# A change to a kernel

A Trainium2 kernel in raw Bass. Each change is traced through the code before it is run; then its result is given, and at the end why.

## The inputs

From the reference program:

~~~python
kernel_name = 'mk_prb_d1_jaxref_r8_5cb91b'
~~~

The reference program's inputs, by name, type and shape:

~~~text
L0_attn_x: float32 [16, 256, 128]
L0_attn_Wq: float32 [128, 128]
L0_attn_bq: float32 [128]
L0_attn_Wk: float32 [128, 128]
L0_attn_bk: float32 [128]
L0_attn_Wv: float32 [128, 128]
L0_attn_bv: float32 [128]
L0_attn_Wo: float32 [128, 128]
L0_attn_bo: float32 [128]
L0_attn_rel_k: float32 [257, 8]
L0_attn_rel_v: float32 [257, 8]
L0_ffn_W1: float32 [512, 128]
L0_ffn_b1: float32 [512]
L0_ffn_W2: float32 [128, 512]
L0_ffn_b2: float32 [128]
~~~

## The kernel

This version passes the check below. Parts that the changes do not touch are left out, as marked.

~~~python
import math
from contextlib import ExitStack
import numpy as np
import concourse.bass as bass
from concourse import mybir
F32 = mybir.dt.float32
F16 = mybir.dt.float16
BF16 = mybir.dt.bfloat16
ALU = mybir.AluOpType
ACT = mybir.ActivationFunctionType
X_AXIS = mybir.AxisListType.X
B, S, D = 16, 256, 128
H = 16
HD = D // H
M = 128
NREL = 2 * M + 1
FF = 4 * D
P = 128
TOK = B * S
KH = S // P
FT = FF // P
G, HH = 4, 4
PARTS = 3
KR = PARTS * 32
QN = 32
NQB = S // QN
J, Q0 = 4, 8
BG = B // 8
UNITS = B
COLS = H * QN
CH = 4
NCH = TOK // (CH * P)
VD = HH * HD
VC = 2 * VD + 1
RC = 2 * HD + 1
QH = QN // 2
LO = COLS // 2
REL_PARTS = (4, 4, 4, 4, 5, 5, 6)
EW = 2 * S - 1 - 24
ESTART = EW - S
EWIN = S + Q0 - 1
PAD = S - 1 - M
NU = 2 * S - P
LN_EPS = 1e-5
Q_EPS = 1e-5
SCALE = 1.0 / math.sqrt(HD)
def wait(eng, sem, value):
    if isinstance(value, int) and value <= 0:
        return
    eng.wait_ge(sem, value)
def layer_kernel(nc, x, wqT, bq, wkT, bk, wvT, bv, woT, bo, rel_kT, rel_v, w1T, b1, w2T, b2, out):
    ctx = ExitStack()
    with ctx:
        def sb(name, shape, dt):
            return ctx.enter_context(nc.sbuf_tensor(name, shape, dt))
        def sem(name):
            return ctx.enter_context(nc.semaphore(name))
        q_dram = nc.dram_tensor("q_dram", (2, D, TOK), F16, kind="Internal").ap()
        relv_dram = nc.dram_tensor("relv_dram", (2 * S, HD), F32, kind="Internal").ap()
        y_dram = nc.dram_tensor("y_dram", (P, TOK // P, D), F32, kind="Internal").ap()
# ... lines 61 to 64 left out
        hmask = sb("hmask", [P, HH], F32)
        kst = sb("kst", [KR, G, TOK], F16)
        e4 = sb("e4", [KR, EW], F16)
        qbd = sb("qbd", [KR, 2, G, HH, J * 8 * Q0], F16)
        qrel = sb("qrel", [KR, 2, H, J, 8 * Q0], F16)
        v_sb = sb("v_sb", [P, TOK // P, G, VC], F16)
        gv = sb("gv", [P, NU, RC], F16)
        ewin = sb("ewin", [KR, EWIN], F16)
        gwin = sb("gwin", [P, KH, QN, RC], F16)
        attT = sb("attT", [P, B, S], F32)
        xr = sb("xr", [P, BG, S, HD], F32)
# ... lines 76 to 78 left out
        def carve(shape, dt=F32):
            n = int(np.prod(shape)) * (2 if dt == F16 else 4) // 4
            v = big[:, at[0]:at[0] + n]
            at[0] += n
            assert at[0] <= 2 * 8 * KH * COLS
            if dt == F16:
                v = v.bitcast(F16)
            if len(shape) == 1:
                return v
            names = " ".join("abcd"[:len(shape)])
            return v.rearrange(f"p ({names}) -> p {names}", **{c: n for c, n in zip("abcd", shape)})
        x_sb = carve([TOK // P, D])
        xn = carve([2, CH, D])
        xT = carve([2, CH * P])
        hid = carve([FT, CH * P])
        q_hi, q_lo = carve([TOK], F16), carve([TOK], F16)
        k_hi, k_lo = carve([TOK], F16), carve([TOK], F16)
        p32 = sb("p32", [P, 2, KH, COLS], F32)
        p32_flat = p32[:, :, :, :].rearrange("p s k c -> p (s k c)")
        w1_sb = p32_flat[:, 0:2 * FF].rearrange("p (w n) -> p w n", w=2)
        v32 = p32_flat[:, 2 * FF:2 * FF + CH * P]
        eraw = p32_flat[0:KR, 2 * FF + CH * P:2 * FF + CH * P + EW]
        gvraw = attT[:, :, :].rearrange("p b s -> p (b s)")[:, 0:NU * HD].rearrange("p (u d) -> p u d", d=HD)
        wqkv = xr[:, 0, :, :].rearrange("p s d -> p (s d)")[:, 0:3 * D].rearrange("p (w n) -> p w n", w=3)
        bvb = xr[:, 0, :, :].rearrange("p s d -> p (s d)")[:, 3 * D:4 * D]
        bobb = xr[:, 0, :, :].rearrange("p s d -> p (s d)")[:, 4 * D:5 * D]
        bo2b = xr[:, 0, :, :].rearrange("p s d -> p (s d)")[:, 5 * D:6 * D]
        onesf = xr[:, 0, :, :].rearrange("p s d -> p (s d)")[:, 6 * D:7 * D]
        bcol = sb("bcol", [P, 2 + FT], F32)
        rcol = sb("rcol", [KR, 2], F32)
        wabs = sb("wabs", [P, 2], F32)
        wdiv = sb("wdiv", [P, 2], F32)
        wthr = sb("wthr", [P, 4], F32)
        wneg = attT[:, :, :].rearrange("p b s -> p (b s)")[:, NU * HD:NU * HD + 2 * FF].rearrange("p (w n) -> p w n", w=2)
        vare = sb("vare", [P, 2, CH], F32)
        rstd = sb("rstd", [P, 2, CH], F32)
        neghalf = sb("neghalf", [P, CH], F32)
        s0 = sb("s0", [P, COLS], BF16)
        mx = sb("mx", [P, COLS], BF16)
# ... lines 118 to 122 left out
        obd_flat = obd[:, :, :, :, :].rearrange("p s g h d -> p (s g h d)")
        stats = obd_flat[:, 0:2 * CH * 6].rearrange("p (s t n) -> p s t n", s=2, t=CH)
        mv = obd_flat[:, 2 * CH * 6:2 * CH * 9].rearrange("p (s t n) -> p s t n", s=2, t=CH)
        obd2 = sb("obd2", [P, 2, 2, G, HH, HD], F16)
        rrden = sb("rrden", [P, QH], F32)
        rsum = sb("rsum", [P, QH, HD], F32)
        ps_s = ctx.enter_context(nc.psum_tensor("ps_s", [P, 2, KH, COLS], F32))
        ps_t = ctx.enter_context(nc.psum_tensor("ps_t", [P, 512], F32))
        ps_o = ctx.enter_context(nc.psum_tensor("ps_o", [P, 512], F32))
        ps_r = ctx.enter_context(nc.psum_tensor("ps_r", [P, 512], F32))
        ps_y = ctx.enter_context(nc.psum_tensor("ps_y", [P, 512], F32))
        q_out = [sem(f"q_out{i}") for i in range(BG)]
        build_first(nc, locals())
        build_main(nc, locals())
        build_last(nc, locals())
def build_first(nc, v):
    x, out = v["x"], v["out"]
    q_dram, relv_dram, y_dram = v["q_dram"], v["relv_dram"], v["y_dram"]
    v32 = v["v32"]
    x_sb, xn, xT, hid = v["x_sb"], v["xn"], v["xT"], v["hid"]
    q_hi, q_lo, k_hi, k_lo = v["q_hi"], v["q_lo"], v["k_hi"], v["k_lo"]
    kst, e4, v_sb, gv, gvraw, eraw = v["kst"], v["e4"], v["v_sb"], v["gv"], v["gvraw"], v["eraw"]
    wqkv, bvb, bobb, bo2b, onesf, bcol = v["wqkv"], v["bvb"], v["bobb"], v["bo2b"], v["onesf"], v["bcol"]
    wthr, wneg = v["wthr"], v["wneg"]
    w1_sb, wabs, wdiv, rcol = v["w1_sb"], v["wabs"], v["wdiv"], v["rcol"]
    stats, mv, vare, rstd, neghalf = v["stats"], v["mv"], v["vare"], v["rstd"], v["neghalf"]
    identf, identb, minus1, sel, hmask = v["identf"], v["identb"], v["minus1"], v["sel"], v["hmask"]
    ps_s, ps_t, ps_o, ps_r, ps_y = v["ps_s"], v["ps_t"], v["ps_o"], v["ps_r"], v["ps_y"]
    ps_f = ps_s[:, 1, 1, :]
    ctx = ExitStack()
    with ctx:
        def sem(name):
            return ctx.enter_context(nc.semaphore(name))
        w_in, ff_in, pad_in = sem("w_in"), sem("ff_in"), sem("pad_in")
        x_in = [sem(f"x_in{i}") for i in range(2)]
        relv_out, gv_in, pads_ready, e_in = sem("relv_out"), sem("gv_in"), sem("pads_ready"), sem("e_in")
        ones_ready, ident_ready, zero_ready = sem("ones_ready"), sem("ident_ready"), sem("zero_ready")
        dve_step = sem("dve_step")
        wabs_ready, gamma_ready, wq_ready = sem("wabs_ready"), sem("gamma_ready"), sem("wq_ready")
        var_ready, rstd_ready, xn_ready = sem("var_ready"), sem("rstd_ready"), sem("xn_ready")
        xnT_ready, xT_ready = sem("xnT_ready"), sem("xT_ready")
        q_ready, k_ready, v_ready = sem("q_ready"), sem("k_ready"), sem("v_ready")
        qhi_ready, khi_ready, qlo_ready, klo_ready = sem("qhi_ready"), sem("khi_ready"), sem("qlo_ready"), sem("klo_ready")
        v32_ready, v_copied, h_ready, hid_ready, f_ready, y_ready = sem("v32_ready"), sem("v_copied"), sem("h_ready"), sem("hid_ready"), sem("f_ready"), sem("y_ready")
        y_out = sem("y_out")
        kst_in = sem("kst_in")
        q_out = v["q_out"]
        block = ctx.enter_context(nc.Block())
        x_t = x.rearrange("b (h p) d -> p (b h) d", p=P)
        def loop(eng, body):
            body(0, False)
            with eng.Fori(1, NCH // 2 - 1) as i:
                body(i, False)
            body(NCH // 2 - 1, True)
        def tiles(i, p, n=CH):
            return bass.ds(i * (2 * n) + p * n, n)
        @block.sync
        def _(sp):
            half = TOK // P // 2
            sp.dma_start(x_sb[:, 0:half, :], x_t[:, 0:half, :]).then_inc(x_in[0], 16)
            sp.dma_start(wqkv[:, 0, :], v["wqT"]).then_inc(w_in, 16)
            sp.dma_start(wqkv[:, 1, :], v["wkT"]).then_inc(w_in, 16)
            sp.dma_start(wqkv[:, 2, :], v["wvT"]).then_inc(w_in, 16)
            sp.dma_start(bcol[:, 0:1], v["bq"].rearrange("(p o) -> p o", o=1)).then_inc(w_in, 16)
            sp.dma_start(bcol[:, 1:2], v["bk"].rearrange("(p o) -> p o", o=1)).then_inc(w_in, 16)
            with nc.allow_non_contiguous_dma(reason="512 bias values"):
                sp.dma_start(bcol[:, 2:2 + FT], v["b1"].rearrange("(t p) -> p t", p=P)).then_inc(w_in, 16)
            for t, src in ((bvb, "bv"), (bobb, "bo"), (bo2b, "b2")):
                sp.dma_start(t, v[src].rearrange("(o d) -> o d", o=1).to_broadcast([P, D])).then_inc(w_in, 16)
            sp.dma_start(x_sb[:, half:, :], x_t[:, half:, :]).then_inc(x_in[1], 16)
            sp.dma_start(relv_dram[0:PAD, :], v["rel_v"][0:1, :].to_broadcast([PAD, HD])).then_inc(relv_out, 16)
            sp.dma_start(relv_dram[PAD:PAD + NREL, :], v["rel_v"][:, :]).then_inc(relv_out, 16)
            sp.dma_start(relv_dram[PAD + NREL:2 * S, :],
                         v["rel_v"][NREL - 1:NREL, :].to_broadcast([2 * S - PAD - NREL, HD])).then_inc(relv_out, 16)
            sp.wait_ge(relv_out, 48)
            win = bass.AP(tensor=relv_dram.tensor, offset=0, ap=[[HD, P], [1, NU * HD]])
            sp.dma_start(gvraw.rearrange("p u d -> p (u d)"), win).then_inc(gv_in, 16)
            sp.wait_ge(pads_ready, 2)
            for s in range(PARTS):
                for j in range(J):
                    r0, c0 = 32 * s + HD * j, PAD - 24 + 8 * j
                    sp.dma_start(eraw[r0:r0 + HD, c0:c0 + NREL], v["rel_kT"]).then_inc(e_in, 16)
            def body(i, last):
                for p in range(2):
                    c = 2 * i + p
                    sp.wait_ge(klo_ready, c + 1)
                    for g in range(G):
                        for s, src in enumerate((k_hi, k_lo, k_hi)):
                            sp.dma_start(kst[32 * s:32 * s + 32, g, tiles(i, p, CH * P)],
                                         src[32 * g:32 * g + 32, tiles(i, p, CH * P)]).then_inc(kst_in, 16)
                    sp.wait_ge(y_ready, c + 1)
                    sp.dma_start(y_dram[:, tiles(i, p), :], x_sb[:, tiles(i, p), :]).then_inc(y_out, 16)
            loop(sp, body)
            sp.wait_ge(y_out, 16 * NCH)
            sp.wait_ge(kst_in, 16 * PARTS * G * NCH)
        @block.scalar
        def _(act):
            act.dma_start(w1_sb[:, 0, :], v["w1T"]).then_inc(ff_in, 16)
            act.dma_start(w1_sb[:, 1, :].rearrange("p (t n) -> p t n", t=FT),
                          v["w2T"].rearrange("(t p) n -> p t n", p=P)).then_inc(ff_in, 16)
            with nc.allow_non_contiguous_dma(reason="end rows of rel_k"):
                for r in range(KR // HD):
                    act.dma_start(rcol[HD * r:HD * r + HD, 0:1], v["rel_kT"][:, 0:1]).then_inc(pad_in, 16)
                    act.dma_start(rcol[HD * r:HD * r + HD, 1:2], v["rel_kT"][:, NREL - 1:NREL]).then_inc(pad_in, 16)
            def copy_xT(c, p):
                wait(act, xnT_ready, c + 1)
                wait(act, f_ready, c - 1)
                nc.scalar.activation(xT[:, p, :], ps_t[:, :], ACT.Copy).then_inc(xT_ready, 1)
            copy_xT(0, 0)
            act.wait_ge(w_in, 144)
            def body(i, last):
                for p in range(2):
                    c = 2 * i + p
                    act.wait_ge(q_ready, c + 1)
                    for b in range(2):
                        dst = q_hi.rearrange("p (m b q) -> p m b q", m=NQB * J, b=B)[:, :, bass.ds(4 * i + 2 * p + b, 1), :]
                        ins = nc.scalar.activation(dst[:, :, 0, :], ps_o[:, S * b:S * b + S].rearrange("p (m q) -> p m q", q=Q0),
                                                   ACT.Identity, bias=bcol[:, 0:1])
                    ins.then_inc(qhi_ready, 1)
                    act.wait_ge(k_ready, c + 1)
                    nc.scalar.activation(k_hi[:, tiles(i, p, CH * P)], ps_r[:, :], ACT.Identity,
                                         bias=bcol[:, 1:2]).then_inc(khi_ready, 1)
                    for f in range(FT):
                        act.wait_ge(h_ready, c * FT + f + 1)
                        wait(act, f_ready, c)
                        nc.scalar.activation(hid[:, f, :], ps_s[:, 0, f % 2, :], ACT.Relu,
                                             bias=bcol[:, 2 + f:3 + f]).then_inc(hid_ready, 1)
                    if not (last and p == 1):
                        copy_xT(c + 1, 1 - p)
            loop(act, body)
        @block.gpsimd
        def _(pool):
            nc.gpsimd.memset(identf[:, :], 0.0).then_inc(zero_ready, 1)
            nc.gpsimd.memset(onesf, 1.0).then_inc(ones_ready, 1)
            nc.gpsimd.memset(neghalf[:, :], -0.5).then_inc(ones_ready, 1)
            pool.wait_ge(zero_ready, 1)
            nc.gpsimd.affine_select(out=identf[:, :], in_=identf[:, :], compare_op=ALU.not_equal, fill=1.0, base=0,
                                    pattern=[[-1, P]], channel_multiplier=1).then_inc(ident_ready, 1)
            pool.wait_ge(ones_ready, 2)
            def inverse_deviation(c, p):
                pool.wait_ge(var_ready, c + 1)
                nc.gpsimd.tensor_tensor(rstd[:, p, :], vare[:, p, :], neghalf[:, :], ALU.pow).then_inc(rstd_ready, 1)
            inverse_deviation(0, 0)
            nc.gpsimd.memset(v["qbd"][:, :, :, :, :], 0.0)
            nc.gpsimd.memset(v["qrel"][:, :, :, :, :], 0.0)
            def body(i, last):
                for p in range(2):
                    if not (last and p == 1):
                        inverse_deviation(2 * i + p + 1, 1 - p)
            loop(pool, body)
            for bg in range(BG):
                pool.wait_ge(qlo_ready, NCH // 2 * (bg + 1))
                for s, src in enumerate((q_hi, q_lo)):
                    pool.dma_start(q_dram[s].rearrange("p (a m c) -> a p m c", a=BG, m=NQB * J)[bg],
                                   src.rearrange("p (m a c) -> p m a c", a=BG, m=NQB * J)[:, :, bg, :]).then_inc(q_out[bg], 16)
        @block.vector
        def _(dve):
            done = [0]
            def step(ins):
                done[0] = done[0] + 1
                ins.then_inc(dve_step, 1)
                dve.wait_ge(dve_step, done[0])
            def norm(i, p, c):
                for t in range(CH):
                    last = nc.vector.bn_stats(stats[:, p, t, :], x_sb[:, bass.ds(i * 2 * CH + p * CH + t, 1), :][:, 0, :])
                step(last)
                st, m = stats[:, p, :, :], mv[:, p, :, :]
                nc.vector.tensor_tensor(m[:, :, 0], st[:, :, 1], st[:, :, 4], ALU.add)
                nc.vector.tensor_tensor(m[:, :, 1], st[:, :, 1], st[:, :, 4], ALU.subtract)
                step(nc.vector.tensor_tensor(m[:, :, 2], st[:, :, 2], st[:, :, 5], ALU.add))
                nc.vector.tensor_scalar(m[:, :, 0], m[:, :, 0], 0.5, None, ALU.mult)
                nc.vector.tensor_scalar(m[:, :, 2], m[:, :, 2], 1.0 / D, LN_EPS, ALU.mult, ALU.add)
                step(nc.vector.tensor_tensor(m[:, :, 1], m[:, :, 1], m[:, :, 1], ALU.mult))
                nc.vector.scalar_tensor_tensor(out=vare[:, p, :], in0=m[:, :, 1], scalar=0.25, in1=m[:, :, 2],
                                               op0=ALU.mult, op1=ALU.add).then_inc(var_ready, 1)
                dve.wait_ge(rstd_ready, c + 1)
                wait(dve, xnT_ready, c - 1)
                for t in range(CH):
                    last = nc.vector.tensor_scalar(xn[:, p, t, :], x_sb[:, bass.ds(i * 2 * CH + p * CH + t, 1), :][:, 0, :],
                                                   mv[:, p, t, 0:1], rstd[:, p, t:t + 1], ALU.subtract, ALU.mult)
                last.then_inc(xn_ready, 1)
            dve.wait_ge(x_in[0], 16)
            norm(0, 0, 0)
            dve.wait_ge(w_in, 144)
            step(nc.vector.tensor_tensor(bo2b, bo2b, bobb, ALU.add))
            dve.wait_ge(ff_in, 32)
            for w in range(2):
                last = nc.vector.tensor_reduce(wabs[:, w:w + 1], w1_sb[:, w, :], X_AXIS, ALU.add,
                                               apply_absolute_value=True)
            last.then_inc(wabs_ready, 1)
            dve.wait_ge(gamma_ready, 1)
            step(nc.vector.tensor_scalar(wdiv[:, :], ps_y[:, 0:2], 1.0 / (FF * D), Q_EPS, ALU.mult, ALU.add))
            step(nc.vector.tensor_scalar(wthr[:, 0:2], wdiv[:, :], 0.5, None, ALU.mult))
            step(nc.vector.tensor_scalar(wthr[:, 2:4], wdiv[:, :], -0.5, None, ALU.mult))
            for w in range(2):
                step(nc.vector.tensor_scalar(wneg[:, w, :], w1_sb[:, w, :], wthr[:, 2 + w:3 + w], None, ALU.is_lt))
            for w in range(2):
                ins = nc.vector.scalar_tensor_tensor(out=w1_sb[:, w, :], in0=w1_sb[:, w, :], scalar=wthr[:, w:w + 1],
                                                     in1=wneg[:, w, :], op0=ALU.is_gt, op1=ALU.subtract)
            ins.then_inc(wq_ready, 1)
            dve.wait_ge(pad_in, 16 * 2 * KR // HD)
            mid = PAD + M
            nc.vector.tensor_copy(eraw[:, 0:mid], rcol[:, 0:1].to_broadcast([KR, mid])).then_inc(pads_ready, 1)
            nc.vector.tensor_copy(eraw[:, mid:], rcol[:, 1:2].to_broadcast([KR, EW - mid])).then_inc(pads_ready, 1)
            dve.wait_ge(ident_ready, 1)
            nc.vector.tensor_copy(identb[:, :], identf[:, :])
            nc.vector.memset(minus1[:, :], -1.0)
            with nc.allow_low_precision(reason="sums of one 1"):
                nc.vector.tensor_reduce(sel[:, :], identf[:, :].rearrange("p (h q) -> p q h", h=HH), X_AXIS, ALU.add)
            step(nc.vector.memset(hmask[:, :], 0.0))
            for h in range(HH):
                nc.vector.memset(hmask[32 * h:32 * h + 32, h:h + 1], 1.0)
            nc.vector.memset(v_sb[:, :, :, VD:VD + 1], 1.0)
            nc.vector.memset(gv[:, :, HD:HD + 1], 1.0)
            start = done[0]
            def body(i, last):
                done[0] = start + i * 6
                for p in range(2):
                    c = 2 * i + p
                    if not (last and p == 1):
                        norm(i, 1, c + 1) if p == 0 else norm(i + 1, 0, c + 1)
                    dve.wait_ge(qhi_ready, c + 1)
                    for b in range(2):
                        lo, hi = (t.rearrange("p (m b q) -> p m b q", m=NQB * J, b=B)[:, :, bass.ds(4 * i + 2 * p + b, 1), :][:, :, 0, :]
                                  for t in (q_lo, q_hi))
                        ins = nc.vector.scalar_tensor_tensor(
                            out=lo, in0=ps_o[:, S * b:S * b + S].rearrange("p (m q) -> p m q", q=Q0),
                            scalar=bcol[:, 0:1], in1=hi, op0=ALU.add, op1=ALU.subtract)
                    ins.then_inc(qlo_ready, 1)
                    dve.wait_ge(khi_ready, c + 1)
                    nc.vector.scalar_tensor_tensor(
                        out=k_lo[:, tiles(i, p, CH * P)], in0=ps_r[:, :], scalar=bcol[:, 1:2],
                        in1=k_hi[:, tiles(i, p, CH * P)], op0=ALU.add, op1=ALU.subtract).then_inc(klo_ready, 1)
                    dve.wait_ge(v_ready, c + 1)
                    wait(dve, v_copied, 2 * c)
                    nc.vector.tensor_tensor(v32.rearrange("p (t n) -> p t n", t=CH), ps_y[:, :].rearrange("p (t n) -> p t n", t=CH),
                                            bvb.rearrange("p (o n) -> p o n", o=1).to_broadcast([P, CH, D]),
                                            ALU.add).then_inc(v32_ready, 1)
                    dve.wait_ge(v32_ready, c + 1)
                    v4 = v32.rearrange("p (t g e) -> p t g e", t=CH, g=G)
                    v_hi = v_sb[:, tiles(i, p), :, 0:VD]
                    nc.vector.tensor_copy(v_hi, v4).then_inc(v_copied, 1)
                    dve.wait_ge(v_copied, 2 * c + 1)
                    nc.vector.tensor_tensor(v_sb[:, tiles(i, p), :, VD + 1:VC], v4, v_hi,
                                            ALU.subtract).then_inc(v_copied, 1)
                    dve.wait_ge(f_ready, c + 1)
                    nc.vector.tensor_tensor(x_sb[:, tiles(i, p), :], ps_f.rearrange("p (t n) -> p t n", t=CH),
                                            x_sb[:, tiles(i, p), :], ALU.add).then_inc(y_ready, 1)
            body(0, False)
            dve.wait_ge(x_in[1], 16)
            with dve.Fori(1, NCH // 2 - 1) as i:
                body(i, False)
            body(NCH // 2 - 1, True)
            done[0] = start + 6 * (NCH // 2) - 3
            dve.wait_ge(e_in, 16 * PARTS * J)
            step(nc.vector.tensor_copy(e4[:, :], eraw[:, :]))
            nc.vector.tensor_tensor(e4[32:64, :], eraw[32:64, :], e4[32:64, :], ALU.subtract)
            dve.wait_ge(gv_in, 16)
            step(nc.vector.tensor_copy(gv[:, :, 0:HD], gvraw))
            nc.vector.tensor_tensor(gv[:, :, HD + 1:RC], gvraw, gv[:, :, 0:HD], ALU.subtract)
        @block.tensor
        def _(pe):
            def transpose(c, p):
                pe.wait_ge(xn_ready, c + 1)
                wait(pe, xT_ready, c)
                for t in range(CH):
                    ins = nc.tensor.transpose(ps_t[:, P * t:P * t + P], xn[:, p, t, :], identf[:, :])
                ins.then_inc(xnT_ready, 1)
            pe.wait_ge(ident_ready, 1)
            transpose(0, 0)
            pe.wait_ge(wabs_ready, 1)
            pe.wait_ge(ones_ready, 2)
            nc.tensor.matmul(ps_y[:, 0:2], onesf, wabs[:, :], start=True, stop=True).then_inc(gamma_ready, 1)
            pe.wait_ge(w_in, 144)
            pe.wait_ge(wq_ready, 1)
            def body(i, last):
                for p in range(2):
                    c = 2 * i + p
                    pe.wait_ge(xT_ready, c + 1)
                    wait(pe, qlo_ready, c)
                    nc.tensor.matmul(ps_o[:, :], wqkv[:, 0, :], xT[:, p, :], start=True, stop=True).then_inc(q_ready, 1)
                    wait(pe, klo_ready, c)
                    nc.tensor.matmul(ps_r[:, :], wqkv[:, 1, :], xT[:, p, :], start=True, stop=True).then_inc(k_ready, 1)
                    wait(pe, v32_ready, c)
                    for t in range(CH):
                        ins = nc.tensor.matmul(ps_y[:, P * t:P * t + P], xT[:, p, P * t:P * t + P], wqkv[:, 2, :],
                                               start=True, stop=True)
                    ins.then_inc(v_ready, 1)
                    for f in range(FT):
                        wait(pe, hid_ready, c * FT + f - 1)
                        nc.tensor.matmul(ps_s[:, 0, f % 2, :], w1_sb[:, 0, P * f:P * f + P], xT[:, p, :],
                                         start=True, stop=True).then_inc(h_ready, 1)
                    if not (last and p == 1):
                        transpose(c + 1, 1 - p)
                    pe.wait_ge(hid_ready, (c + 1) * FT)
                    wait(pe, y_ready, c)
                    for t in range(CH):
                        for f in range(FT):
                            nc.tensor.matmul(ps_f[:, P * t:P * t + P], hid[:, f, P * t:P * t + P],
                                             w1_sb[:, 1, P * f:P * f + P], start=(f == 0), stop=False)
                        ins = nc.tensor.matmul(ps_f[:, P * t:P * t + P], onesf[0:1, :], bo2b[0:1, :],
                                               start=False, stop=True)
                    ins.then_inc(f_ready, 1)
            loop(pe, body)
def build_main(nc, v):
    q_dram, q_out = v["q_dram"], v["q_out"]
    kst, e4, qbd, qrel, v_sb, gv, probs = v["kst"], v["e4"], v["qbd"], v["qrel"], v["v_sb"], v["gv"], v["probs"]
    s0, p32, rsum = v["s0"], v["p32"], v["rsum"]
    attT, xr, mx, mcol, mdiag = v["attT"], v["xr"], v["mx"], v["mcol"], v["mdiag"]
    obd2, gwin, ewin = v["obd2"], v["gwin"], v["ewin"]
    rden, rmask, obd, rrden, hmask, sel = v["rden"], v["rmask"], v["obd"], v["rrden"], v["hmask"], v["sel"]
    identb, minus1 = v["identb"], v["minus1"]
    ps_s, ps_o, ps_r, ps_y = v["ps_s"], v["ps_o"], v["ps_r"], v["ps_y"]
    ps_tb = v["ps_t"][:, 0:COLS // 2].bitcast(BF16).rearrange("p (g n) -> p g n", g=G)
    o_ps = ps_o[:, 0:G * (VD + 1)].rearrange("p (g e) -> p g e", g=G)
    r_ps = ps_r[:, 0:QH * RC].rearrange("p (q e) -> p q e", e=RC)
    y_ps = ps_y[:, 0:8 * QN].rearrange("p (b q) -> p b q", b=8)
    NDMA = 2 * PARTS * 4
    ctx = ExitStack()
    with ctx:
        def sem(name):
            return ctx.enter_context(nc.semaphore(name))
# ... lines 445 to 456 left out
        def loop(eng, body):
            body(0, False)
            with eng.Fori(1, NQB - 1) as qb:
                body(qb, False)
            body(NQB - 1, True)
        def unit(qb, k):
            if k < 0 and isinstance(qb, int) and qb == 0:
                return None
            return (qb - 1, k + UNITS) if k < 0 else (qb, k)
        q_src = q_dram.rearrange("s (h d) (a n c) -> s a h d n c", d=HD, a=BG, n=NQB)
        @block.sync
        def _(sp):
            def body(qb, last):
                for bg in range(BG):
                    su = qb * BG + bg
                    if isinstance(qb, int) and qb == 0:
                        sp.wait_ge(q_out[bg], 32)
                    wait(sp, scores_ready, 8 * (su - 1))
                    for s in range(PARTS):
                        part = 1 if s == 2 else 0
                        for k in range(4):
                            src = q_src[part, bg].rearrange("(g k) d n c -> k d g n c", k=HH)[k, :, :, bass.ds(qb, 1), :]
                            sp.dma_start(qbd[32 * s + HD * k:32 * s + HD * k + HD, bg, :, k, :],
                                         src[:, :, 0, :]).then_inc(q_in[bg], 16)
                            src = q_src[part, bg].rearrange("h d n c -> d h n c")[:, :, bass.ds(qb, 1), 64 * k:64 * k + 64]
                            sp.dma_start(qrel[32 * s + HD * k:32 * s + HD * k + HD, bg, :, k, :],
                                         src[:, :, 0, :]).then_inc(q_in[bg], 16)
            loop(sp, body)
        @block.tensor
        def _(pe):
            def scores(qb, k):
# ... lines 488 to 491 left out
                for kh in range(KH):
                    wait(pe, (exp0_ready, exp_ready)[kh], UNITS * qb + k - 1)
                    bank = ps_s[:, k % 2, kh, :]
                    for g in range(G):
                        rhs = qbd[:, k // 8, g, :, :].rearrange("p h (j b q) -> p (h j) b q", j=J, b=8)[:, :, k % 8, :]
                        nc.tensor.matmul(bank[:, P * g:P * g + P], kst[:, g, S * k + P * kh:S * k + P * kh + P], rhs,
                                         start=(g == 0), stop=False, skip_group_check=True)
                    for q in range(Q0):
                        rhs = qrel[:, k // 8, :, :, :].rearrange("p h j (b q) -> p (h j) b q", b=8)[:, :, k % 8, q]
                        lhsT = ewin[:, P * kh + Q0 - 1 - q:P * kh + Q0 - 1 - q + P]
                        ins = nc.tensor.matmul(bank.rearrange("p (m q) -> p m q", q=Q0)[:, :, q], lhsT, rhs,
                                               start=False, stop=(q == Q0 - 1), skip_group_check=True)
                    ins.then_inc((half_ready, scores_ready)[kh], 1)
            def pv(qb, k):
# ... lines 506 to 510 left out
                for g in range(G):
                    for kh in range(KH):
                        hi, lo = (probs[:, k // 8, x, kh, k % 8, P * g:P * g + P] for x in range(2))
                        val = v_sb[:, KH * k + kh, g, :]
                        nc.tensor.matmul(o_ps[:, g, :], hi, val[:, 0:VD + 1], start=(g == 0 and kh == 0), stop=False,
                                         skip_group_check=True)
                        nc.tensor.matmul(o_ps[:, g, 0:VD], hi, val[:, VD + 1:VC], start=False, stop=False,
                                         skip_group_check=True)
                        ins = nc.tensor.matmul(o_ps[:, g, :], lo, val[:, 0:VD + 1], start=False,
                                               stop=(g == G - 1 and kh == KH - 1), skip_group_check=True)
                ins.then_inc(pv_ready, 1)
            def transposed(qb, k):
                pe.wait_ge(obd_lo_ready, UNITS * qb + k + 1)
                if k % 8 == 0:
                    wait(pe, oT_copied, BG * qb + k // 8)
                for x in range(2):
                    ins = nc.tensor.matmul(y_ps[:, k % 8, :], obd2[:, k % 2, x, :, :, :].rearrange("p g h d -> p (g h d)"), sel[:, :],
                                           start=(x == 0), stop=(x == 1))
                ins.then_inc(oT_ready, 1)
            def relative(qb, bg, part):
                first, last = sum(REL_PARTS[:part]), sum(REL_PARTS[:part + 1])
                if first % QH == 0:
                    wait(pe, rsum_ready, 2 * (BG * qb + bg) + first // QH)
                if first == 0 and bg == 0:
                    pe.wait_ge(gwin_ready, qb + 1)
                for q in range(first, last):
                    for kh in range(KH):
                        hi, lo = (probs[:, bg, x, kh, :, :].rearrange("p b (h q) -> p (b h) q", q=QN)[:, :, q] for x in range(2))
                        win = gwin[:, kh, QN - 1 - q, :]
                        nc.tensor.matmul(r_ps[:, q % QH, :], hi, win, start=(q % QH == 0 and kh == 0), stop=False,
                                         skip_group_check=True)
                        ins = nc.tensor.matmul(r_ps[:, q % QH, 0:HD + 1], lo, win[:, 0:HD + 1], start=False,
                                               stop=(q % QH == QH - 1 and kh == KH - 1), skip_group_check=True)
                if last % QH == 0:
                    ins.then_inc(rel_ready, 1)
            def relative_step(qb, k):
                for bg in range(BG):
                    for back in range(2):
                        part = k + UNITS * back - (10 + 8 * bg)
                        if 0 <= part < len(REL_PARTS) and not (back and isinstance(qb, int) and qb == 0):
                            relative(qb - back, bg, part)
            def body(qb, last):
                for k in range(UNITS):
                    n = UNITS * qb + k
                    pe.wait_ge(max_ready, n + 1)
                    wait(pe, mcol_ready, n)
                    for g in range(G):
                        ins = nc.tensor.transpose(ps_tb[:, g, :], mx[:, P * g:P * g + P], identb[:, :])
                    ins.then_inc(maxT_ready, 1)
                    if unit(qb, k - 3):
                        pv(*unit(qb, k - 3))
                    if k < UNITS - 1:
                        scores(qb, k + 1)
                    elif not last:
                        scores(qb + 1, 0)
                    pe.wait_ge(mdiag_ready, n + 1)
                    for kh in range(KH):
                        ins = nc.tensor.matmul(ps_s[:, k % 2, kh, :], minus1[:, :], mdiag[:, :, :].rearrange("p g n -> p (g n)"),
                                               start=False, stop=True, skip_group_check=True)
                        ins.then_inc((shifted0, shifted)[kh], 1)
                    if unit(qb, k - 4):
                        transposed(*unit(qb, k - 4))
                    relative_step(qb, k)
# ... lines 574 to 583 left out
        def _(act):
            def copy_oT(qb, bg):
                act.wait_ge(oT_ready, 8 * (BG * qb + bg + 1))
                nc.scalar.activation(attT[:, 8 * bg:8 * bg + 8, bass.ds(qb * QN, QN)], y_ps[:, :, :],
                                     ACT.Copy).then_inc(oT_copied, 1)
            def copy_half(qb, k):
                n = UNITS * qb + k
                act.wait_ge(half_ready, n + 1)
                wait(act, max_ready, n)
                nc.scalar.activation(s0[:, :], ps_s[:, k % 2, 0, :], ACT.Copy).then_inc(half_copied, 1)
            def exponentials(qb, k):
                n = UNITS * qb + k
                act.wait_ge(shifted0, n + 1)
                wait(act, lo_ready, n - 1)
                wait(act, pool_lo_ready, n - 1)
                nc.scalar.activation(p32[:, k % 2, 0, :], ps_s[:, k % 2, 0, :], ACT.Exp, scale=SCALE).then_inc(exp0_ready, 1)
                act.wait_ge(shifted, n + 1)
                nc.scalar.activation(p32[:, k % 2, 1, :], ps_s[:, k % 2, 1, :], ACT.Exp, scale=SCALE).then_inc(exp_ready, 1)
            def high_part(qb, k):
                n = UNITS * qb + k
                act.wait_ge(exp0_ready, n + 1)
                if k % 8 == 0:
                    wait(act, rel_ready, 2 * (BG * qb + k // 8 - 1))
                nc.scalar.activation(probs[:, k // 8, 0, 0, k % 8, :], p32[:, k % 2, 0, :], ACT.Copy).then_inc(hi0_ready, 1)
                act.wait_ge(exp_ready, n + 1)
                nc.scalar.activation(probs[:, k // 8, 0, 1, k % 8, :], p32[:, k % 2, 1, :], ACT.Copy).then_inc(hi_ready, 1)
            def high_outputs(qb, k):
                n = UNITS * qb + k
                act.wait_ge(obd_ready, n + 1)
                wait(act, oT_ready, n - 1)
                nc.scalar.activation(obd2[:, k % 2, 0, :, :, :], obd[:, k % 2, :, :, :], ACT.Copy).then_inc(obd_hi_ready, 1)
            def body(qb, last):
                for k in range(UNITS):
                    if unit(qb, k - 1):
                        exponentials(*unit(qb, k - 1))
                    if unit(qb, k - 4):
                        high_outputs(*unit(qb, k - 4))
                    if k == 12:
                        copy_oT(qb, 0)
                    if k == 4 and unit(qb, -1):
                        copy_oT(qb - 1, 1)
                    if k < UNITS - 1:
                        copy_half(qb, k + 1)
                    elif not last:
                        copy_half(qb + 1, 0)
                    if unit(qb, k - 1):
                        high_part(*unit(qb, k - 1))
                    if k == UNITS - 2 and not last:
                        act.wait_ge(scores_ready, UNITS * (qb + 1))
                        rel_k_window(qb + 1)
                    if k == 9:
                        if unit(qb, -1):
                            act.wait_ge(rel_ready, 4 * qb)
                        for kh in range(KH):
                            win = gv[:, bass.ds(qb * -QN + (P * kh + S - QN), QN), :]
                            ins = nc.scalar.activation(gwin[:, kh, :, :], win, ACT.Copy)
                        ins.then_inc(gwin_ready, 1)
            def rel_k_window(qb):
                nc.scalar.activation(ewin[:, :], e4[:, bass.ds(qb * -QN + (ESTART - Q0 + 1), EWIN)], ACT.Copy).then_inc(ewin_ready, 1)
            rel_k_window(0)
            copy_half(0, 0)
# ... lines 645 to 651 left out
        def low_part(engine, k, kh, c0, c1):
            return engine.tensor_tensor(probs[:, k // 8, 1, kh, k % 8, c0:c1], p32[:, k % 2, kh, c0:c1],
                                        probs[:, k // 8, 0, kh, k % 8, c0:c1], ALU.subtract)
        @block.gpsimd
        def _(pool):
            def low_outputs(qb, k):
                pool.wait_ge(obd_hi_ready, UNITS * qb + k + 1)
                nc.gpsimd.tensor_tensor(obd2[:, k % 2, 1, :, :, :], obd[:, k % 2, :, :, :], obd2[:, k % 2, 0, :, :, :],
                                        ALU.subtract).then_inc(obd_lo_ready, 1)
            def low_parts(qb, k):
                pool.wait_ge(hi0_ready, UNITS * qb + k + 1)
                low_part(nc.gpsimd, k, 0, LO, COLS)
                pool.wait_ge(hi_ready, UNITS * qb + k + 1)
                low_part(nc.gpsimd, k, 1, 0, COLS).then_inc(pool_lo_ready, 1)
            def body(qb, last):
                for k in range(UNITS):
                    if unit(qb, k - 4):
                        low_outputs(*unit(qb, k - 4))
                    if unit(qb, k - 1):
                        low_parts(*unit(qb, k - 1))
            loop(pool, body)
            low_parts(NQB - 1, UNITS - 1)
            for k in range(UNITS - 4, UNITS):
                low_outputs(NQB - 1, k)
        @block.vector
        def _(dve):
            def maximum(qb, k):
                n = UNITS * qb + k
                dve.wait_ge(half_copied, n + 1)
                dve.wait_ge(scores_ready, n + 1)
                nc.vector.tensor_tensor(mx[:, :], s0[:, :], ps_s[:, k % 2, 1, :], ALU.max).then_inc(max_ready, 1)
            def low_parts(qb, k):
                dve.wait_ge(hi0_ready, UNITS * qb + k + 1)
                low_part(nc.vector, k, 0, 0, LO).then_inc(lo_ready, 1)
            def denominators(qb, k):
                dve.wait_ge(pv_ready, UNITS * qb + k + 1)
                nc.vector.reciprocal(rden[:, :], o_ps[:, :, VD]).then_inc(rden_ready, 1)
            def denominators_by_head(qb, k):
                dve.wait_ge(rden_ready, UNITS * qb + k + 1)
                nc.vector.tensor_tensor(rmask[:, :, :], rden[:, :].rearrange("p (g o) -> p g o", o=1).to_broadcast([P, G, HH]),
                                        hmask[:, :].rearrange("p (o h) -> p o h", o=1).to_broadcast([P, G, HH]),
                                        ALU.mult).then_inc(rmask_ready, 1)
            def mask_outputs(qb, k):
                n = UNITS * qb + k
                dve.wait_ge(rmask_ready, n + 1)
                wait(dve, obd_lo_ready, n - 1)
                nc.vector.tensor_tensor(obd[:, k % 2, :, :, :], o_ps[:, :, 0:VD].rearrange("p g (h d) -> p g h d", h=HH),
                                        rmask[:, :, :].rearrange("p g (h o) -> p g h o", o=1).to_broadcast([P, G, HH, HD]),
                                        ALU.mult).then_inc(obd_ready, 1)
            def sum_relative(qb, bg, half):
                done = 2 * (BG * qb + bg) + half + 1
                dve.wait_ge(rel_ready, done)
                dve.wait_ge(rel_copied, done - 1)
                nc.vector.reciprocal(rrden[:, :], r_ps[:, :, HD]).then_inc(rrden_ready, 1)
                pairs = bass.AP(tensor=r_ps.tensor, offset=r_ps.offset,
                                ap=[list(r_ps.ap[0]), [RC, QH], [1, HD], [HD + 1, 2]])
                nc.vector.tensor_reduce(rsum[:, :, :], pairs, X_AXIS, ALU.add).then_inc(rsum_ready, 1)
            def divide_relative(qb, bg, half):
                done = 2 * (BG * qb + bg) + half + 1
                dve.wait_ge(rrden_ready, done)
                dve.wait_ge(rsum_ready, done)
                nc.vector.tensor_tensor(xr[:, bg, bass.ds(qb * QN + QH * half, QH), :], rsum[:, :, :],
                                        rrden[:, :].rearrange("p (q o) -> p q o", o=1).to_broadcast([P, QH, HD]),
                                        ALU.mult).then_inc(rel_copied, 1)
            def relative_of(qb, k):
                for bg in range(BG):
                    for half in range(2):
                        at = 14 + 8 * bg + 3 * half
                        if k == at % UNITS and (at < UNITS or unit(qb, -1)):
                            return qb - at // UNITS, bg, half
            def body(qb, last):
                for k in range(UNITS):
                    n = UNITS * qb + k
                    dve.wait_ge(maxT_ready, n + 1)
                    nc.vector.tensor_reduce(mcol[:, k % 2, :], ps_tb, X_AXIS, ALU.max).then_inc(mcol_ready, 1)
                    if unit(qb, k - 3):
                        denominators(*unit(qb, k - 3))
                    dve.wait_ge(mcol_ready, n + 1)
                    wait(dve, shifted, n)
                    nc.vector.tensor_tensor(mdiag[:, :, :], identb[:, :].rearrange("p (o n) -> p o n", o=1).to_broadcast([P, G, P]),
                                            mcol[:, k % 2, :].rearrange("p (g o) -> p g o", o=1).to_broadcast([P, G, P]),
                                            ALU.mult).then_inc(mdiag_ready, 1)
                    if unit(qb, k - 3):
                        denominators_by_head(*unit(qb, k - 3))
                    rel = relative_of(qb, k)
                    if rel:
                        sum_relative(*rel)
                    if k < UNITS - 1:
                        maximum(qb, k + 1)
                    elif not last:
                        maximum(qb + 1, 0)
                    if unit(qb, k - 3):
                        mask_outputs(*unit(qb, k - 3))
                    if unit(qb, k - 1):
                        low_parts(*unit(qb, k - 1))
                    if rel:
                        divide_relative(*rel)
# ... lines 749 to 758 left out
def build_last(nc, v):
    xr, attT, identf, big, y_dram, out = v["xr"], v["attT"], v["identf"], v["big"], v["y_dram"], v["out"]
    ps_s, ps_t, ps_o, ps_r, ps_y = v["ps_s"], v["ps_t"], v["ps_o"], v["ps_r"], v["ps_y"]
    NT = TOK // P
# ... lines 763 to 770 left out
    with ctx:
        def sem(name):
            return ctx.enter_context(nc.semaphore(name))
# ... lines 774 to 776 left out
        PARTS_ = [(bg, qh) for bg in range(BG) for qh in range(KH)]
# ... lines 778 to 780 left out
        def _(sp):
            sp.dma_start(wo_sb, v["woT"]).then_inc(wo_in, 16)
            sp.dma_start(y_sb, y_dram[:, :, :]).then_inc(y_in, 16)
            for m, (bg, qh) in enumerate(PARTS_):
                sp.wait_ge(y_ready, 2 * (m + 1))
                sp.dma_start(out_t[qh, :, 8 * bg:8 * bg + 8, :], y_v[:, qh, 8 * bg:8 * bg + 8, :]).then_inc(y_out, 16)
            sp.wait_ge(y_out, 16 * len(PARTS_))
        @block.tensor
        def _(pe):
            pe.wait_ge(wo_in, 16)
            for m, (bg, qh) in enumerate(PARTS_):
                for half in range(2):
                    wait(pe, orel_ready, 2 * (m - 1) + half + 1)
                    for d in range(4):
                        ins = nc.tensor.transpose(ps_s[:, 0, half, P * d:P * d + P],
                                                  xr[:, bg, P * qh:P * qh + P, 4 * half + d], identf[:, :])
                    ins.then_inc(d_ready, 1)
                pe.wait_ge(orel_ready, 2 * (m + 1))
                for half in range(2):
                    wait(pe, oT_ready, 2 * (m - 1) + half + 1)
                    for b in range(4):
                        ins = nc.tensor.transpose(ps_s[:, 1, half, P * b:P * b + P],
                                                  orel[:, m % 2, 4 * half + b, :, :].rearrange("p h d -> p (h d)"), identf[:, :])
                    ins.then_inc(relT_ready, 1)
                for half in range(2):
                    pe.wait_ge(oT_ready, 2 * m + half + 1)
                    wait(pe, y_ready, 2 * (m - 1) + half + 1)
                    for b in range(4):
                        ins = nc.tensor.matmul((ps_t, ps_o)[half][:, P * b:P * b + P],
                                               oT[:, m % 2, P * (4 * half + b):P * (4 * half + b) + P], wo_sb[:, :],
                                               start=True, stop=True)
                    ins.then_inc(out_ready, 1)
        @block.scalar
        def _(act):
            for m in range(len(PARTS_)):
                for half in range(2):
                    act.wait_ge(d_ready, 2 * m + half + 1)
                    wait(act, relT_ready, 2 * (m - 1))
                    nc.scalar.activation(orel[:, m % 2, :, :, 4 * half:4 * half + 4],
                                         ps_s[:, 0, half, :].rearrange("p (d b h) -> p b h d", d=4, b=8),
                                         ACT.Copy).then_inc(orel_ready, 1)
        @block.vector
        def _(dve):
            dve.wait_ge(y_in, 16)
            for m, (bg, qh) in enumerate(PARTS_):
                for half in range(2):
                    dve.wait_ge(relT_ready, 2 * m + half + 1)
                    b0 = 8 * bg + 4 * half
                    nc.vector.tensor_tensor(oT[:, m % 2, 4 * P * half:4 * P * half + 4 * P].rearrange("p (b q) -> p b q", b=4),
                                            ps_s[:, 1, half, :].rearrange("p (b q) -> p b q", b=4),
                                            attT[:, b0:b0 + 4, P * qh:P * qh + P], ALU.add).then_inc(oT_ready, 1)
                for half in range(2):
                    dve.wait_ge(out_ready, 2 * m + half + 1)
                    b0 = 8 * bg + 4 * half
                    nc.vector.tensor_tensor(y_v[:, qh, b0:b0 + 4, :], (ps_t, ps_o)[half][:, :].rearrange("p (b n) -> p b n", b=4),
                                            y_v[:, qh, b0:b0 + 4, :], ALU.add).then_inc(y_ready, 1)
def kernel(**inputs):
    import concourse.bacc as bacc
# ... lines 839 to 845 left out
    for name, short in names.items():
# ... lines 847 to 849 left out
        args[short] = nc.dram_tensor(f"in_{short}", a.shape, mybir.dt.from_np(a.dtype), kind="ExternalInput").ap()
    out = nc.dram_tensor("out", (B, S, D), F32, kind="ExternalOutput").ap()
# ... lines 852 to 855 left out
~~~

## The check

Each version is built for the chip and then run in the instruction-level simulator with its race detector on. The run must end, and the outputs must be finite and agree with the reference within bounds. A version can fail by a data race, a semaphore race, a deadlock, NaN or inf, wrong values, a read of memory that it has not written, or a refusal by the build. The simulator fills memory that was never written with NaN and refuses most reads of bytes that still belong to an earlier tile.

## Change 1, to the kernel above

~~~diff
--- before.py
+++ after.py
@@ -154,10 +154,10 @@
         def sem(name):
             return ctx.enter_context(nc.semaphore(name))
         w_in, ff_in, pad_in = sem("w_in"), sem("ff_in"), sem("pad_in")
-        x_in = [sem(f"x_in{i}") for i in range(2)]
+        x_in = [sem(f"x_in{i}") for i in range(3)]
         relv_out, gv_in, pads_ready, e_in = sem("relv_out"), sem("gv_in"), sem("pads_ready"), sem("e_in")
         ones_ready, ident_ready, zero_ready = sem("ones_ready"), sem("ident_ready"), sem("zero_ready")
-        dve_step = sem("dve_step")
+        dve_step, tab_ready = sem("dve_step"), sem("tab_ready")
         wabs_ready, gamma_ready, wq_ready = sem("wabs_ready"), sem("gamma_ready"), sem("wq_ready")
         var_ready, rstd_ready, xn_ready = sem("var_ready"), sem("rstd_ready"), sem("xn_ready")
         xnT_ready, xT_ready = sem("xnT_ready"), sem("xT_ready")
@@ -179,7 +179,7 @@
         @block.sync
         def _(sp):
             half = TOK // P // 2
-            sp.dma_start(x_sb[:, 0:half, :], x_t[:, 0:half, :]).then_inc(x_in[0], 16)
+            sp.dma_start(x_sb[:, 0:CH, :], x_t[:, 0:CH, :]).then_inc(x_in[0], 16)
             sp.dma_start(wqkv[:, 0, :], v["wqT"]).then_inc(w_in, 16)
             sp.dma_start(wqkv[:, 1, :], v["wkT"]).then_inc(w_in, 16)
             sp.dma_start(wqkv[:, 2, :], v["wvT"]).then_inc(w_in, 16)
@@ -189,7 +189,8 @@
                 sp.dma_start(bcol[:, 2:2 + FT], v["b1"].rearrange("(t p) -> p t", p=P)).then_inc(w_in, 16)
             for t, src in ((bvb, "bv"), (bobb, "bo"), (bo2b, "b2")):
                 sp.dma_start(t, v[src].rearrange("(o d) -> o d", o=1).to_broadcast([P, D])).then_inc(w_in, 16)
-            sp.dma_start(x_sb[:, half:, :], x_t[:, half:, :]).then_inc(x_in[1], 16)
+            sp.dma_start(x_sb[:, CH:half, :], x_t[:, CH:half, :]).then_inc(x_in[1], 16)
+            sp.dma_start(x_sb[:, half:, :], x_t[:, half:, :]).then_inc(x_in[2], 16)
             sp.dma_start(relv_dram[0:PAD, :], v["rel_v"][0:1, :].to_broadcast([PAD, HD])).then_inc(relv_out, 16)
             sp.dma_start(relv_dram[PAD:PAD + NREL, :], v["rel_v"][:, :]).then_inc(relv_out, 16)
             sp.dma_start(relv_dram[PAD + NREL:2 * S, :],
@@ -221,9 +222,9 @@
             act.dma_start(w1_sb[:, 1, :].rearrange("p (t n) -> p t n", t=FT),
                           v["w2T"].rearrange("(t p) n -> p t n", p=P)).then_inc(ff_in, 16)
             with nc.allow_non_contiguous_dma(reason="end rows of rel_k"):
-                for r in range(KR // HD):
-                    act.dma_start(rcol[HD * r:HD * r + HD, 0:1], v["rel_kT"][:, 0:1]).then_inc(pad_in, 16)
-                    act.dma_start(rcol[HD * r:HD * r + HD, 1:2], v["rel_kT"][:, NREL - 1:NREL]).then_inc(pad_in, 16)
+                for end in range(2):
+                    src = bass.AP(tensor=v["rel_kT"].tensor, offset=end * (NREL - 1), ap=[[0, KR // HD], [NREL, HD], [1, 1]])
+                    act.dma_start(rcol[:, end:end + 1], src).then_inc(pad_in, 16)
             def copy_xT(c, p):
                 wait(act, xnT_ready, c + 1)
                 wait(act, f_ready, c - 1)
@@ -311,7 +312,7 @@
                                                apply_absolute_value=True)
             last.then_inc(wabs_ready, 1)
             dve.wait_ge(gamma_ready, 1)
-            step(nc.vector.tensor_scalar(wdiv[:, :], ps_y[:, 0:2], 1.0 / (FF * D), Q_EPS, ALU.mult, ALU.add))
+            step(nc.vector.tensor_scalar(wdiv[:, :], ps_f[:, 0:2], 1.0 / (FF * D), Q_EPS, ALU.mult, ALU.add))
             step(nc.vector.tensor_scalar(wthr[:, 0:2], wdiv[:, :], 0.5, None, ALU.mult))
             step(nc.vector.tensor_scalar(wthr[:, 2:4], wdiv[:, :], -0.5, None, ALU.mult))
             for w in range(2):
@@ -320,7 +321,7 @@
                 ins = nc.vector.scalar_tensor_tensor(out=w1_sb[:, w, :], in0=w1_sb[:, w, :], scalar=wthr[:, w:w + 1],
                                                      in1=wneg[:, w, :], op0=ALU.is_gt, op1=ALU.subtract)
             ins.then_inc(wq_ready, 1)
-            dve.wait_ge(pad_in, 16 * 2 * KR // HD)
+            dve.wait_ge(pad_in, 32)
             mid = PAD + M
             nc.vector.tensor_copy(eraw[:, 0:mid], rcol[:, 0:1].to_broadcast([KR, mid])).then_inc(pads_ready, 1)
             nc.vector.tensor_copy(eraw[:, mid:], rcol[:, 1:2].to_broadcast([KR, EW - mid])).then_inc(pads_ready, 1)
@@ -368,18 +369,19 @@
                     dve.wait_ge(f_ready, c + 1)
                     nc.vector.tensor_tensor(x_sb[:, tiles(i, p), :], ps_f.rearrange("p (t n) -> p t n", t=CH),
                                             x_sb[:, tiles(i, p), :], ALU.add).then_inc(y_ready, 1)
+            dve.wait_ge(x_in[1], 16)
             body(0, False)
-            dve.wait_ge(x_in[1], 16)
+            dve.wait_ge(x_in[2], 16)
+            dve.wait_ge(e_in, 16 * PARTS * J)
+            nc.vector.tensor_copy(e4[:, :], eraw[:, :]).then_inc(tab_ready, 1)
+            dve.wait_ge(gv_in, 16)
+            nc.vector.tensor_copy(gv[:, :, 0:HD], gvraw).then_inc(tab_ready, 1)
+            dve.wait_ge(tab_ready, 2)
+            nc.vector.tensor_tensor(e4[32:64, :], eraw[32:64, :], e4[32:64, :], ALU.subtract)
+            nc.vector.tensor_tensor(gv[:, :, HD + 1:RC], gvraw, gv[:, :, 0:HD], ALU.subtract)
             with dve.Fori(1, NCH // 2 - 1) as i:
                 body(i, False)
             body(NCH // 2 - 1, True)
-            done[0] = start + 6 * (NCH // 2) - 3
-            dve.wait_ge(e_in, 16 * PARTS * J)
-            step(nc.vector.tensor_copy(e4[:, :], eraw[:, :]))
-            nc.vector.tensor_tensor(e4[32:64, :], eraw[32:64, :], e4[32:64, :], ALU.subtract)
-            dve.wait_ge(gv_in, 16)
-            step(nc.vector.tensor_copy(gv[:, :, 0:HD], gvraw))
-            nc.vector.tensor_tensor(gv[:, :, HD + 1:RC], gvraw, gv[:, :, 0:HD], ALU.subtract)
         @block.tensor
         def _(pe):
             def transpose(c, p):
@@ -392,9 +394,8 @@
             transpose(0, 0)
             pe.wait_ge(wabs_ready, 1)
             pe.wait_ge(ones_ready, 2)
-            nc.tensor.matmul(ps_y[:, 0:2], onesf, wabs[:, :], start=True, stop=True).then_inc(gamma_ready, 1)
+            nc.tensor.matmul(ps_f[:, 0:2], onesf, wabs[:, :], start=True, stop=True).then_inc(gamma_ready, 1)
             pe.wait_ge(w_in, 144)
-            pe.wait_ge(wq_ready, 1)
             def body(i, last):
                 for p in range(2):
                     c = 2 * i + p
@@ -408,6 +409,8 @@
                         ins = nc.tensor.matmul(ps_y[:, P * t:P * t + P], xT[:, p, P * t:P * t + P], wqkv[:, 2, :],
                                                start=True, stop=True)
                     ins.then_inc(v_ready, 1)
+                    if isinstance(i, int) and c == 0:
+                        pe.wait_ge(wq_ready, 1)
                     for f in range(FT):
                         wait(pe, hid_ready, c * FT + f - 1)
                         nc.tensor.matmul(ps_s[:, 0, f % 2, :], w1_sb[:, 0, P * f:P * f + P], xT[:, p, :],
~~~

### Trace

1. Hunks in order.
- `x_in` grows from two semaphores to three, and `tab_ready` is added.
- The first x load covers tiles 0:CH. A second covers CH:half (on `x_in[1]`) and a third covers half: (on `x_in[2]`).
- The 24 small loads of `rcol` become two loads through a hand-built `bass.AP` with a zero step. The wait on `pad_in` becomes 32.
- The weight-scale matmul and its DVE read move from `ps_y[:, 0:2]` to `ps_f[:, 0:2]`.
- DVE waits for `x_in[1]` before `body(0, False)` and for `x_in[2]` after it.
- The `e4` and `gv` work moves from after the last body to between body 0 and the Fori. `tab_ready` replaces `step`, and the `done[0]` reset goes.
- PE's `wait_ge(wq_ready, 1)` moves from before the loop to after the c = 0 v matmuls.

2. x tiles. TOK = 4096, so there are 32 tiles, half = 16, CH = 4, NCH = 8. `norm(0, 0, 0)` reads tiles 0..3 behind `x_in[0]` ≥ 16, and that load covers exactly 0:4. Body 0 calls `norm(0, 1, 1)` on tiles 4..7 and `norm(1, 0, 2)` on tiles 8..11, both inside 4:16 and behind `x_in[1]`. It adds into tiles 0..7. The Fori runs i = 1, 2. At i = 1, p = 1, `norm(2, 0, 4)` reads tiles 16..19, which are behind `x_in[2]`. The last body reads up to tile 31. Each semaphore has one DMA of 16, so no partial count can satisfy a wait early. SP reads x_sb only after `y_ready`, which follows the DVE add.

3. `rcol` loads. KR = 96 and HD = 8, so the source is [12, 8, 1] with steps 0, NREL, 1: 96 elements. The destination `rcol[:, end:end + 1]` is [96, 1]. Destination partition 8r + d gets source element d·257 + end·256, which is rel_kT row d, column 0 or 256. The old pair of loads gave the same. The row step 257 assumes `rel_kT` is [HD, NREL] contiguous. The load `eraw[r0:r0 + HD, c0:c0 + NREL]` from the whole of `rel_kT` shows that shape, and it is an input declared from an array; the line that maps the names is left out.

4. Is that DMA legal? The Trainium skill's DMA page warns about SBUF-side patterns whose later dims step partitions. Here the SBUF side has partitions in dim 0 alone, and the split is on the DRAM side. A repeated source is allowed there. The two shapes differ in rank but agree in count (96) and order. Whether the builder wants identical shapes is not shown by any printed line, so this stays a residual risk. The calls sit under `allow_non_contiguous_dma`. Two DMAs of 16 make 32, which is the new wait, and both increments are needed to reach it.

5. Moved scale matmul. `ps_f = ps_s[:, 1, 1, :]` is a 2 KiB bank of its own. PE writes columns 0:2 with `start=True`, DVE waits `gamma_ready` and reads. Who writes this bank next? The c = 0 FFN second matmuls do, after `hid_ready` ≥ 4. PE has by then also passed `wq_ready`, which DVE raises after the `wdiv` step has completed. The write is ordered behind the read. The first matmul there has `start=(f == 0)`, so old bits are cleared. The h matmuls use `ps_s[:, 0, 0 or 1, :]`, which are other banks.

6. What did the removed early `wq_ready` wait protect? The q, k and v matmuls of c = 0 now run while DVE may still be quantising.
- They read `wqkv` (behind `w_in` ≥ 144, still waited) and `xT[:, 0, :]` (behind `xT_ready` ≥ 1).
- They write ps_o, ps_r and ps_y. Could DVE still be reading ps_y for the scale? It no longer does, because that read is now in ps_f.
- ps_o and ps_r have no earlier user in the block.
- ACT reads ps_o and ps_r after `q_ready` and `k_ready`. It writes q_hi and k_hi, which DVE does not touch before its body.
- `w1_sb` is first read by the h matmul at c = 0, f = 0. The wait sits immediately before that loop, and `c == 0` is true at i = 0, p = 0. Later reads follow on the same queue.
- `bo2b` was completed by a `step` before `wabs_ready`, which PE still waits for.

7. Could the early start deadlock? PE's v matmuls at c = 0 have no `v32_ready` wait, and then PE waits for `wq_ready`. DVE reaches that through `x_in[0]`, `rstd_ready`, `w_in`, `ff_in` and `gamma_ready`, none of which needs PE work past the scale matmul. ACT waits for `h_ready` only after its loads are issued, so `pad_in` still arrives.

8. Do DVE's new waits between the bodies close a cycle? `e_in` ≥ 16·3·4 = 192 with J = 4, twelve DMAs. SP issues them before its loop, after `relv_out` 48 and `pads_ready` 2; DVE raises `pads_ready` before body 0. `gv_in` depends only on `relv_out`. None of these loads waits on DVE work that lies beyond these waits. PE, ACT and Pool merely stall.

9. Memory of the moved work. EW = 487, so `eraw` is p32 columns 1536..2022. `w1_sb` is 0..1023 and `v32` is 1024..1535, so they are disjoint. `gvraw` is attT columns 0..3071, `wneg` 3072..4095. `e4` and `gv` have no other writer in the loop, apart from the earlier memset of `gv` column HD, which is disjoint from 0:HD and HD+1:RC. Their readers are in the next build function, after this block ends.

10. Same-engine hazards. The Trainium skill says a DVE read after write needs a semaphore even in program order. The copies into e4 and gv each raise `tab_ready`, and the wait for 2 requires both. Then `e4[32:64]` is read and overwritten at the same addresses by one subtract, as before, and `gv` low reads the finished high part. Both inputs of the e4 subtract start at partition 32, those of the gv subtract at 0, so there is no mixed-quadrant pair.

11. `done` arithmetic. `body(i)` sets done to start + 6i, and each norm makes three steps. Body 0 has two norms, so done ends at start + 6, matching i = 1. Body 2 ends at start + 18, matching i = 3. The inserted work no longer calls `step`, so it adds nothing to `dve_step`; had it done so, the loop values would have drifted. The removed reset served only the moved steps.

12. Weighing. The counts, banks and waits all close. The riskiest ordering is the early v matmul into ps_y, closed by the scale read now being in `ps_f[:, 0:2]`. The w1 read is closed by `pe.wait_ge(wq_ready, 1)` ahead of the first h matmul. The remaining doubt is the builder's acceptance of the [96, 1] against [12, 8, 1] DMA. The expected outcome is a pass.

Verdict before the run: it passes the check (chance of passing: 86 in 100).

### Result

The version passed the check.

## Why change 1 passed

A near version failed with a data race:

~~~text
PsumBankConflict: PSUM bank conflict (core 0): DVE READ(ps_y) and the earlier PE WRITE(ps_y) both use PSUM bank 7, partitions 0-31, and nothing orders them: the earlier instruction is PE instruction #11 and engine DVE is only synchronized with PE instructions through #5.
Prior Instruction I-1198 :  PE Matmult out=[dt.float32@ps_y_set+384:[[512, 128], [1, 128]]] in=[dt.float32@xr_set+256:[[4096, 128], [1, 128]], dt.float32@big_set+5504:[[16384, 128], [1, 128]]] start_tensor_calc=True stop_tensor_calc=True tile_size=(128, 128) tile_position=(0, 0)  update:S[v_ready]++1
[cut]
~~~

From that version to this one:

~~~diff
--- before.py
+++ after.py
@@ -313,5 +313,5 @@
             last.then_inc(wabs_ready, 1)
             dve.wait_ge(gamma_ready, 1)
-            step(nc.vector.tensor_scalar(wdiv[:, :], ps_y[:, 0:2], 1.0 / (FF * D), Q_EPS, ALU.mult, ALU.add))
+            step(nc.vector.tensor_scalar(wdiv[:, :], ps_f[:, 0:2], 1.0 / (FF * D), Q_EPS, ALU.mult, ALU.add))
             step(nc.vector.tensor_scalar(wthr[:, 0:2], wdiv[:, :], 0.5, None, ALU.mult))
             step(nc.vector.tensor_scalar(wthr[:, 2:4], wdiv[:, :], -0.5, None, ALU.mult))
@@ -395,5 +395,5 @@
             pe.wait_ge(wabs_ready, 1)
             pe.wait_ge(ones_ready, 2)
-            nc.tensor.matmul(ps_y[:, 0:2], onesf, wabs[:, :], start=True, stop=True).then_inc(gamma_ready, 1)
+            nc.tensor.matmul(ps_f[:, 0:2], onesf, wabs[:, :], start=True, stop=True).then_inc(gamma_ready, 1)
             pe.wait_ge(w_in, 144)
             def body(i, last):
~~~

The weakest place is the removal of `pe.wait_ge(wq_ready, 1)` ahead of the PE loop. The c = 0 q, k and v matmuls may now run while DVE is still reading the weight scale.

In the near version that scale was in `ps_y[:, 0:2]`, the bank the v matmuls write. The order there is four transposes (#1 to #4), the scale matmul (#5), q (#6), k (#7) and v (#8 to #11). The message fits exactly: DVE is synchronized through #5 by `gamma_ready`, and #11 writes `ps_y_set+384`. The line of the DVE read is cut, but it is the `wdiv` one: the only other DVE read of `ps_y` follows `dve.wait_ge(v_ready, c + 1)`, and the two lines that differ move just the scale matmul and the `wdiv` read. Before the change, `wq_ready` held PE back until that read was done.

Here both sides use `ps_f`, which is `ps_s[:, 1, 1, :]`. Its next writers are the second feed-forward matmuls, which follow the moved `pe.wait_ge(wq_ready, 1)`. That wait also guards the first `w1_sb` read by the h matmuls.

The rule is the message's, and the Trainium skill's PSUM page agrees: two engines on one bank and quadrant must be ordered, whatever the columns. The page makes an overlap an error on the chip too; the near version was not run there.

The trace in hindsight. The forecast was right. Step 6 decided it, naming the v matmuls into `ps_y` and the scale read now in `ps_f`, with step 5 ordering the next writer of `ps_f` behind `wq_ready`. The pass settles step 4's doubt: the build accepts the [96, 1] destination against the [12, 8, 1] source. It also settles step 3, which rested on a left-out line for the contiguous layout of `rel_kT`, since the values agreed with the reference.

To carry over. When a wait is moved later on the PE queue, list each PSUM bank written by the matmuls that now run before it, and check that no other engine's read of that bank was ordered only by that wait.
